# A change to a kernel

A Trainium2 kernel in raw Bass. Each change is traced through the code before it is run; then its result is given, and at the end why.

## The inputs

From the reference program:

~~~python
kernel_name = 'mk_perceiver_d1_seqx_r8_b33bd4'
~~~

The reference program's inputs, by name, type and shape:

~~~text
x: float32 [4, 128, 128]
ctx_1024: float32 [4, 2048, 128]
L0_xattn_w_q: float32 [128, 1024]
L0_xattn_w_k: float32 [128, 1024]
L0_xattn_w_v: float32 [128, 1024]
L0_xattn_w_o: float32 [1024, 128]
L0_attn_W_Q: float32 [8, 128, 16]
L0_attn_W_K: float32 [8, 128, 16]
L0_attn_W_V: float32 [8, 128, 16]
L0_attn_W_G: float32 [128, 128]
L0_attn_W_O: float32 [128, 128]
L0_attn_gn_weight: float32 [128]
L0_attn_gn_bias: float32 [128]
L0_ffn_q_nw: float32 [255, 128]
L0_ffn_q_nb: float32 [255]
L0_ffn_q_w1: float32 [256, 128, 16]
L0_ffn_q_b1: float32 [256, 16]
L0_ffn_q_w2: float32 [256, 16, 128]
L0_ffn_q_b2: float32 [256, 128]
L0_ffn_k_nw: float32 [255, 128]
L0_ffn_k_nb: float32 [255]
L0_ffn_k_w1: float32 [256, 128, 16]
L0_ffn_k_b1: float32 [256, 16]
L0_ffn_k_w2: float32 [256, 16, 128]
L0_ffn_k_b2: float32 [256, 128]
L0_ffn_v_nw: float32 [255, 128]
L0_ffn_v_nb: float32 [255]
L0_ffn_v_w1: float32 [256, 128, 16]
L0_ffn_v_b1: float32 [256, 16]
L0_ffn_v_w2: float32 [256, 16, 128]
L0_ffn_v_b2: float32 [256, 128]
L0_ffn_f_nw: float32 [255, 128]
L0_ffn_f_nb: float32 [255]
L0_ffn_f_w1: float32 [256, 128, 16]
L0_ffn_f_b1: float32 [256, 16]
L0_ffn_f_w2: float32 [256, 16, 128]
L0_ffn_f_b2: float32 [256, 128]
~~~

## The kernel

This version passes the check below. Parts that the changes do not touch are left out, as marked.

~~~python
import concourse.bass as bass
from concourse import mybir
from contextlib import ExitStack
F32 = mybir.dt.float32
F32R = mybir.dt.float32r
BF16 = mybir.dt.bfloat16
I32 = mybir.dt.int32
ALU = mybir.AluOpType
ACT = mybir.ActivationFunctionType
AXX = mybir.AxisListType.X
P = 128
D = 128
B = 4
NK = 2048
H, DH = 16, 64
HEADS = B * H
PAIRS = HEADS // 2
PPB = H // 2
KT = NK // P
CH = 4
KPC = KT // CH
RH, RE = 8, 16
LEAVES, NODES, DEPTH, LW = 256, 255, 8, 16
NCH = LEAVES // P
W1 = D * LW
UP_ROW = W1 + LW
DOWN_ROW = W1 + D
EPS = 1e-5
QSCALE = DH ** -0.5
FSCALE = D ** -0.5
PE_AT = dict(of="PE", xn1_t=42, qk=43, vg=44, score0=45, score1=46, yv=47, gated_t=50, wo=51, xf_t=53,
             logits=54, logits_v=56, paths=55, path_v=57, qk_t=67, att=67.5, attp_t=69, attv=71, y_t=72, logits_f=73,
             path_f=73.5)
ACT_AT = dict(of="ACT", xn1_t=43, vg=45, square=48, gated_t=51, xf_t=54, down0=62, down1=64, down2=68, qk_t=67,
              att=68, attp_t=69, y_t=72, gelu=82, down3=84)
DVE_AT = dict(of="DVE", x1=41, xn1=42, rope=44, silu=45, decay0=46, decay1=47, norm=49, x2=52, xf=53, turns=55, turns_v=57, pick=56,
              pick_v=58, hid0=60, hid1=62, hid2=67, out0=65, out1=66, attmax=68, y=72, turns_f=73,
              pick_f=74, hid3=81)
POOL_AT = dict(of="Pool", root1=41, rope=44, mask_q=44, gain=47, gate=49, root2=52, gather_up01=56, gather_up2=58,
# ... lines 40 to 42 left out
BEFORE_LAST_AT = {
# ... lines 44 to 68 left out
LAST_AT = {
# ... lines 70 to 99 left out
LAST = max(int(u) for t in (PE_AT, ACT_AT, DVE_AT, POOL_AT) for u in t.values() if u != t["of"])
SLOTS = H * (B - 1) + LAST // 2 + 1
WARM = {("logits_f", B - 2): 2, ("path_f", B - 2): 1, ("gated_t", B - 1): 4, ("xf_t", B - 1): 12}
WARM_THIRD, WARM_LAST, WARM_BLOCKS = 18, 3, 5
def steps_at(table, slot, place):
    moved = {B - 2: BEFORE_LAST_AT, B - 1: LAST_AT}
    out = []
    for b in range(B):
        own = {k: u for (engine, k), u in moved.get(b, {}).items() if engine == table["of"]}
        out += [(k, b) for k, u in (table | own).items() if k != "of" and 2 * H * b + u == 2 * slot + place]
    return out
def shares(b, t):
    if b == B - 1:
        return ((0, 10, 0), (7, 10, 0), (7, 10, 0), (8, 8, 4))[t]
    return (0, LW, 0) if (b, t) == (B - 2, 3) else (LW, LW // 2, 0)
def query_pair(slot):
    return (slot + 2) // 2 if slot % 2 == 0 and (slot + 2) // 2 < PAIRS else None
def o_pair(slot):
    return (slot - 5) // 2 if slot % 2 and 0 <= (slot - 5) // 2 < PAIRS else None
def wqk_pair(slot):
    return (slot + 3) // 2 if slot % 2 and (slot + 3) // 2 < PPB else None
DRAIN = [
# ... lines 122 to 125 left out
def ring_items(slot):
    if slot >= HEADS:
        return DRAIN[slot - HEADS] if slot - HEADS < len(DRAIN) else []
    out = [("T", slot - 2, g) for g in range(CH)] if slot >= 2 else []
    if any(pair(slot) is not None for pair in (query_pair, o_pair, wqk_pair)):
        out.append(("X", slot, 0))
    return out
VALUE_PE = {0: ["turn0"], 1: ["join0", "turn1"], 2: ["join1", "turn2"], 3: ["join2"], 4: ["queries"], 6: ["turn3"], 8: ["join3"]}
VALUE_ACT = VALUE_PE | {0: [], 1: ["turn0", "join0", "turn1"]}
FIRST_WARM = 9
VALUE_IN_AV = ("turn0", "turn1", "join1")
BIAS_SLOT, WAYS_SLOT = 18, 20
FIRST_BLOCKS, MORE_BLOCKS = 4, 8
RING, BY_DVE, BY_ACT = {}, {}, {}
# ... lines 140 to 146 left out
RING_ORDER = list(RING)
def program(nc, x, ctx_rows, ctx_t, wq_t, wk_t, w_v, w_o, w_small, xpos, decay, head_mask, gn_wb, node_w,
            node_b, up_rows, down_rows, leaf_ids, ident_in, out):
    es = ExitStack()
    with es:
        def sb(name, shape, dt=F32):
            return es.enter_context(nc.sbuf_tensor(name, shape, dt))
        def pb(name, shape):
            return es.enter_context(nc.psum_tensor(name, shape, F32))
        def sem(name):
            return es.enter_context(nc.semaphore(name))
# ... lines 158 to 191 left out
        qk_ab, qk_x = sb("qk_ab", [P, 4, P]), sb("qk_x", [P, 2, P])
        qk_a, qk_b = qk_ab[:, 0:2, :], qk_ab[:, 2:4, :]
        v_sb, silu = sb("v_sb", [P, D]), sb("silu", [P, D])
        qmask = sb("qmask", [P, RH, P])
        sm = qmask
        gsq = sb("gsq", [P, RH])
        yc, ysq, gate, gated = (qk_ab[:, i, :] for i in range(4))
        gain, shift = sb("gain", [P, D]), qk_x[:, 0, :]
        right = sb("right", [P, 3, NCH, P], BF16)
        hit = sb("hit", [P, 3, LEAVES], BF16)
        chosen = sb("chosen", [P, 4])
        idx = sb("idx", [P, 4], I32)
        leaf = [sb("leaf0", [P, UP_ROW])] + [sb(f"leaf{i}", [P, DOWN_ROW]) for i in (1, 2, 3)] + [sb("leaf4", [P, UP_ROW])]
        prob_room = prob[:].rearrange("p a k -> p (a k)")
        wo = leaf[2][0:DH, 0:H * D].rearrange("p (h n) -> p h n", h=H)
        wv = leaf[3][:, 0:H * DH]
        wv_t = leaf[3][0:DH, H * DH:H * DH + 4 * D].rearrange("p (h n) -> p h n", h=4)
        nb_rows = leaf[4][0:4, 0:LEAVES]
        way_t = leaf[1][:, 0:NCH * LEAVES].rearrange("p (c n) -> p c n", c=NCH)
        tier = leaf[1][:, NCH * LEAVES:NCH * LEAVES + P]
        tally = leaf[1][:, NCH * LEAVES + P:NCH * LEAVES + P + NCH]
        wq_rows, wk_rows = (leaf[i][0:DH, 0:H * D].rearrange("p (h d) -> p h d", h=H) for i in (0, 1))
        def by_head(w):
            return w.rearrange("(h p) d -> p h d", p=DH)
        def by_key_tile(chunk):
            return chunk.rearrange("p (k d) -> p k d", d=D)
        def up_rows_at(b, t):
            return leaf[(0, 1, 4, 0 if b == B - 1 else 2)[t]][:, 0:UP_ROW]
        def down_rows_at(b, t):
            if b == B - 1 and t < 3:
                return (prob_room[:, 0:DOWN_ROW], w_room[:, 0, :], w_room[:, 1, :])[t]
            return leaf[(2, 3, 1, 1 if b == B - 1 else 3)[t]][:]
        hid = sb("hid", [P, 4, LW])
# ... lines 225 to 231 left out
        ys = [y[:]] * (B - 1) + [stage[:, 1, D:2 * D]]
# ... lines 233 to 238 left out
        xf_ps, y_ps, hid_ps = ps_av[:, 0:D], ps_av[:, D:2 * D], ps_ring[:, 0, 0:4 * LW].rearrange("p (t l) -> p t l", t=4)
        def logits_at(b, t):
            if b == B - 1 and t < 3:
                o = (0, 512, 1536)[t]
                return ps_s[:, o:o + NCH * P]
            return ps_rest[b][:, LEAVES * (t % 2):LEAVES * (t % 2 + 1)]
        def sum_at(t):
            o = (0, P, 512, 1024)[t]
            return ps_s[:, o:o + P]
        def paths_at(b, t):
            if b == B - 1 and t < 3:
                return (ps_s[:, 1024:1024 + LEAVES], ps_ring[:, 0, 0:LEAVES], ps_s[:, NK - LEAVES:NK])[t]
            o = LEAVES * (0, 1, 1, 0)[t]
            return ps_rest[b][:, o:o + LEAVES]
        names = """
            ld_x ld_x_rest ld_ident ld_wqk ld_wqk_next warm_ready ld_st0 ld_st1 ld_st2 ld_st3 ld_wv ld_wo ld_rest got_up0 got_up1 got_up2
            got_up3 got_down0 got_down1 got_down2 got_down3 ct_hi_ready c_hi_ready stored
            var_ready rstd_ready eg_plus gate_ready xn_ready xnt_done xnt_ready ld_wqk_rest wqk_done wqk_ready
            q0_done q0_ready ct_split c_split s_done negmax_ready exp_done ring_filled ring_free
            ring_taken block_ready own_ready third_blocks third_sum sum_done v_copied ap_scaled v_weighed v_summed roped root_ready gain_ready scaled group_root ysq_ready wv_centred qmask_last hi_done av_done av_taken dve_link pool_link wv_turned wvt_ready wvo_done wvo_ready xn1_ready xn1t_done
            xn1t_ready gatedt_ready xft_ready qkt_ready apt_ready yt_ready qk_done qk_copied
            qkx_ready qmask_ready vg_done v_ready eg_ready silu_ready rsum_ready sc_done
            sm_ready y_done gated_ready gatedt_done wo_done xf_ready xft_done lg_done turned
            walked picked nb_turned nb_ready ways_built tally_ready ways_turned ways_ready up_ready hid_ready h_ready h_last relu_done xf_copied res_ready v_out_ready gelu_done weighed down_ready leaf_taken ff_pre
            xl_ready idx_ready qkt_done at_done nm_ready ap_ready apt_done yv_done y_ready
            yt_done out_ready""".split()
        S = {n: sem(n) for n in names}
        block = es.enter_context(nc.Block())
        def part(pair, kt):
            return (0, kt) if kt < KT // 2 else (1 + pair % 2, kt - KT // 2)
        def halved(b, t):
            return t != 2
        def h_done(b, t):
            if t == 3:
                return S["gelu_done"], b + 1
            return (S["h_last"], t + 1) if b == B - 1 else (S["h_ready"], 3 * b + t + 1)
        def by_tree(b, t):
            return 3 * b + (t + 1 if b == B - 1 else max(t, 1))
        def variances(b, i):
            return 3 + 3 * b + i
        def value_room(k):
            return ps_av[:] if k in VALUE_IN_AV else ps_m[:]
        def vg_at(b):
            return ps_s[:, 512:1024] if b == B - 1 else ps_m[:]
        def score_at(b, second):
            return ps_s[:, 1024 + 512 * second:1536 + 512 * second] if b == B - 1 else ps_m[:]
        def y_at(b):
            return ps_av[:, 0:P] if b == B - 1 else ps_m[:, 0:P]
        def masked_queries(engine, second):
            hs = slice(4 * second, 4 * second + 4)
            q = qk_x[:, 0:1, :].to_broadcast([P, 4, P])
            own_rows = hmask[:, hs].rearrange("p (h o) -> p h o", o=1).to_broadcast([P, 4, P])
            return engine.tensor_tensor(qmask[:, hs, :], q, own_rows, ALU.mult)
        def store(sp, b):
            sp.wait_ge(S["out_ready"], b + 1)
            sp.dma_start(out[b], done).then_inc(S["stored"], 16)
        @block.sync
        def _(sp):
            def load_ct(i):
                b, c = i // CH, i % CH
                if b:
                    sp.wait_ge(S["c_split"], CH * (b - 1) + c + 1)
                sp.dma_start(stage[:, c, :], ctx_t[b, :, 512 * c:512 * (c + 1)]).then_inc(S[f"ld_st{c}"], 16)
            def load_c(i):
                b, c = i // CH, i % CH
                sp.wait_ge(S["ct_split"], i + 1)
                rows = ctx_rows[b, 512 * c:512 * (c + 1), :]
                sp.dma_start(by_key_tile(stage[:, c, :]), rows.rearrange("(k p) d -> p k d", p=P))\
                    .then_inc(S[f"ld_st{c}"], 16)
# ... lines 308 to 334 left out
            store(sp, B - 1)
            sp.wait_ge(S["stored"], 16 * B)
        @block.tensor
        def _(pe):
            def mm(o, l, r, start=True, stop=True):
                return nc.tensor.matmul(o, l, r, start=start, stop=stop)
            def ring_slot(item):
                i = RING[item]
                if i >= 2:
                    before = RING_ORDER[i - 2]
                    if before in BY_DVE:
                        pe.wait_ge(S["ring_free"], BY_DVE[before])
                    if before in BY_ACT:
                        pe.wait_ge(S["ring_taken"], BY_ACT[before])
                return ps_ring[:, i % 2, :]
            def warm(count):
                for i in range(count):
                    mm(ps_ring[:, 1, :], ways[:, 0, 0:P], ways[:].rearrange("p c n -> p (c n)"))
            def node_logits(b, t, x_t):
                o = logits_at(b, t)
                for c in range(NCH):
                    last = mm(o[:, P * c:P * (c + 1)], nw[:, t, P * c:P * (c + 1)], x_t)
                return last
            def tree_paths(b, t):
                for c in range(NCH):
                    last = mm(paths_at(b, t), right[:, t % 3, c, :], ways[:, c, :], c == 0, c == NCH - 1)
                return last
            def leaf_sum(t, pieces=None):
                rows, n = down_rows_at(B - 1, t), shares(B - 1, t)[1]
                o = sum_at(t)
                def add(block, first=False, last=False):
                    return mm(o, block, ident[:], first, last) if t < 2 else mm(o, ident[:], block, first, last)
                def by_act(first, end):
                    for l in range(first, end):
                        pe.wait_ge(S["block_ready"], 10 * t + l + 1)
                        last = add(rows[:, D * l:D * (l + 1)], False, t < 3 and l == n - 1)
                    return last
# ... lines 372 to 394 left out
            def value_sum(by_pool):
                rows, o = down_rows_at(B - 2, 2), ps_av[:, 2 * P:3 * P]
                if by_pool:
                    pe.wait_ge(S["av_taken"], PAIRS)
                    pe.wait_ge(S["got_down2"], 16 * (B - 1))
                    mm(o, ident[:], rows[:, W1:DOWN_ROW], True, False)
                    pe.wait_ge(S["v_weighed"], 1)
# ... lines 402 to 408 left out
            def third_sum():
                rows, o = down_rows_at(B - 2, 3), ps_m[:, 2 * P:3 * P]
                pe.wait_ge(S["res_ready"], B - 1)
                mm(o, ident[:], res[B - 2], True, False)
                warm(WARM_THIRD)
                pe.wait_ge(S["got_down3"], 16 * (B - 1))
                mm(o, ident[:], rows[:, W1:DOWN_ROW], False, False)
                for l in range(shares(B - 2, 3)[1]):
                    pe.wait_ge(S["third_blocks"], l + 1)
                    last = mm(o, ident[:], rows[:, D * l:D * (l + 1)], False, l == shares(B - 2, 3)[1] - 1)
                last.then_inc(S["third_sum"], 1)
            def turn_ways():
                pe.wait_ge(S["nb_ready"], 1)
                pe.wait_ge(S["tally_ready"], 1)
                for c in range(NCH):
                    for half_no in range(NCH):
                        at = P * (NCH * c + half_no)
                        last = nc.tensor.transpose(ps_m[:, at:at + P], way_t[:, half_no, P * c:P * (c + 1)], ident[:])
                last.then_inc(S["ways_turned"], 1)
            def turn_biases():
                pe.wait_ge(S["ld_rest"], 16 * 8)
                pe.wait_ge(S["wvo_ready"], 4)
                pe.wait_ge(S["ways_built"], 1)
                for c in range(NCH):
                    last = nc.tensor.transpose(ps_m[:, 4 * c:4 * c + 4], nb_rows[:, P * c:P * (c + 1)], ident[0:4, 0:4])
                last.then_inc(S["nb_turned"], 1)
# ... lines 435 to 573 left out
            def transposes(n, g):
                pe.wait_ge(S["exp_done"], 2 * n + g // 2 + 1)
                o = ring_slot(("T", n, g))
                for i in range(KPC):
                    k = (KPC * g + i) * P
                    last = nc.tensor.transpose(o[:, i * P:(i + 1) * P], prob[:, n % 2, k:k + P], ident[:])
                last.then_inc(S["ring_filled"], 1)
            def context_half(pair, half_no):
                b = pair // PPB
                pe.wait_ge(S["ring_free"], BY_DVE[("T", 2 * pair + 1, 2 * half_no + 1)])
                if pair % PPB == 0:
                    pe.wait_ge(S["c_split"], CH * b + 2 * (half_no + 1))
                if half_no == 0 and pair >= 1:
                    pe.wait_ge(S["av_taken"], pair)
                context_quarter(pair, 2 * half_no)
                context_quarter(pair, 2 * half_no + 1).then_inc(S["av_done"], 1)
            def context_quarter(pair, quarter):
                for kt in range(KPC * quarter, KPC * (quarter + 1)):
                    pp, row = part(pair, kt)
                    first, end = kt == 0, kt == KT - 1
                    mm(ps_av[:, 0:2 * P], c_hi[:, kt, :], pt_hi[:, pp, row, :], first, False)
                    mm(ps_av[:, 0:2 * P], c_hi[:, kt, :], pt_lo[:, pp, row, :], False, False)
                    last = mm(ps_av[:, 0:2 * P], c_lo[:, kt, :], pt_hi[:, pp, row, :], False, end)
                return last
            def queries(pair, o):
                for j in range(2):
                    last = mm(o[:, j * P:(j + 1) * P], wqk[:, (2 * pair + j) % H, :], xn_t[:, pair // PPB, :])
                return last
            def outputs(pair, o):
                pe.wait_ge(S["av_taken"], pair + 1)
                for j in range(2):
                    last = mm(o[:, j * P:(j + 1) * P], av_sb[:, j * P:(j + 1) * P], wvo[:, (2 * pair + j) % H, :])
                return last
# ... lines 607 to 629 left out
            def wqk_products(pair, o):
                for j in range(2):
                    last = mm(o[:, j * D:(j + 1) * D], wq_rows[:, 2 * pair + j, :], wk_rows[:, 2 * pair + j, :])
                return last
# ... lines 634 to 734 left out
        def _(act):
            def rest(k, b):
# ... lines 737 to 760 left out
                elif k == "vg":
# ... lines 762 to 767 left out
                    act.wait_ge(S["eg_ready"], b + 1)
                    nc.scalar.add(silu[:], silu[:], 1.0).then_inc(S["eg_plus"], 1)
                elif k == "square":
                    act.wait_ge(S["y_done"], b + 1)
# ... lines 772 to 794 left out
                elif k == "y_t":
                    act.wait_ge(S["yt_done"], b + 1)
                    nc.scalar.copy(tr[:, 1, :], m[:, P:2 * P]).then_inc(S["yt_ready"], 1)
                    if b == B - 1:
                        act.wait_ge(S["yv_done"], b + 1)
                        nc.scalar.copy(ys[b], y_ps).then_inc(S["y_ready"], 1)
                elif k == "gelu":
                    if b < B - 1:
                        act.wait_ge(S["hid_ready"], 4 * b + 4)
                    else:
                        act.wait_ge(S["ff_pre"], 1)
                    nc.scalar.activation(hid[:, 3, :], hid[:, 3, :], ACT.Gelu).then_inc(S["gelu_done"], 1)
            def down_part(b, t, first, end):
                if first == 0:
                    act.wait_ge(*h_done(b, t))
                    act.wait_ge(S[f"got_down{t}"], 16 * (b + 1))
                w = down_rows_at(b, t)
                for l in range(first, end):
# ... lines 813 to 816 left out
                    elif (b, t) == (B - 2, 3):
                        last.then_inc(S["third_blocks"], 1)
                if end == shares(b, t)[1] and b < B - 1 and (b, t) != (B - 2, 3):
                    last.then_inc(S["weighed"], 1)
            def upper_pt(n, g):
                i = RING[("T", n, g)]
                act.wait_ge(S["ring_filled"], i + 1)
                pp, row = part(n // 2, KPC * g)
                nc.scalar.copy(pt_hi[:, pp, row:row + KPC, P * (n % 2):P * (n % 2 + 1)],
                               ps_ring[:, i % 2, :].rearrange("p (k q) -> p k q", k=KPC)).then_inc(S["hi_done"], 1)
            def take_context(pair):
                act.wait_ge(S["av_done"], 2 * pair + 2)
                nc.scalar.copy(av_sb[:], ps_av[:, 0:2 * P]).then_inc(S["av_taken"], 1)
            def upper_ct(i):
                b, c = i // CH, i % CH
                act.wait_ge(S[f"ld_st{c}"], 16 * (2 * b + 1))
                if b:
                    act.wait_ge(S["s_done"], CH * (H * b - 1) + c + 1)
                nc.scalar.copy(ct_hi[:, 512 * c:512 * (c + 1)], stage[:, c, :]).then_inc(S["ct_hi_ready"], 1)
            def upper_c(i):
                b, c = i // CH, i % CH
                act.wait_ge(S[f"ld_st{c}"], 16 * (2 * b + 2))
                if b:
                    act.wait_ge(S["av_done"], 2 * PPB * b - 1 + c // 2)
                nc.scalar.copy(c_hi[:, KPC * c:KPC * (c + 1), :], by_key_tile(stage[:, c, :]))\
                    .then_inc(S["c_hi_ready"], 1)
            act.dma_start(wq_rows[:, 0:2, :], by_head(wq_t)[:, 0:2, :]).then_inc(S["ld_wqk"], 16)
            act.dma_start(ident[:], ident_in).then_inc(S["ld_ident"], 16)
            act.dma_start(wq_rows[:, 2:4, :], by_head(wq_t)[:, 2:4, :]).then_inc(S["ld_wqk_next"], 16)
            act.dma_start(wk_rows[:, 2:4, :], by_head(wk_t)[:, 2:4, :]).then_inc(S["ld_wqk_next"], 16)
            def wqk_scaled(first, count, src):
                return nc.scalar.activation(wqk[:, first:first + count, :], src.rearrange("p (h d) -> p h d", d=D),
                                            ACT.Copy, scale=QSCALE)
# ... lines 850 to 954 left out
        def _(dve):
            links = [0]
            his = [0]
            def link(ins):
                links[0] += 1
                ins.then_inc(S["dve_link"], 1)
                dve.wait_ge(S["dve_link"], links[0])
            def tt(o, a, b_, op):
                return nc.vector.tensor_tensor(o, a, b_, op)
            def statistics(src):
                link(nc.vector.bn_stats(st6[:, 0, :], src))
                link(nc.vector.bn_aggr(mv[:, 0, :], st6[:, 0, :]))
            def normalised(dst, src, column):
                return nc.vector.tensor_scalar(dst, src, mv[:, 0, 0:1], rstd[:, column:column + 1],
                                               ALU.subtract, ALU.mult)
            def turns(b, t, count, m):
                lg = m.rearrange("p (t c n) -> p t c n", t=count, c=NCH)
                o, bias = right[:, t % 3:t % 3 + count], nb[:].rearrange("p c (t o) -> p t c o", o=1)[:, t:t + count]
                return tt(o, bias.to_broadcast([P, count, NCH, P]), lg, ALU.is_lt)
            def pick(b, t):
                dve.wait_ge(S["walked"], by_tree(b, t))
                return nc.vector.scalar_tensor_tensor(hit[:, t % 3], paths_at(b, t), -0.5, lid[:].rearrange("p e k -> p (e k)"),
                                                      ALU.is_gt, ALU.mult, accum_out=chosen[:, t:t + 1])\
                    .then_inc(S["picked"], 1)
            def first_product(t):
                n = shares(B - 1, t)[0]
                w = up_rows_at(B - 1, t)[:, D * n:W1].rearrange("p (l d) -> p l d", d=D)
                src = (xf_ps if t < 3 else y_ps).rearrange("p (o d) -> p o d", o=1).to_broadcast([P, LW - n, D])
                dve.wait_ge(S[f"got_up{t}"], 16 * B)
                if t < 3:
                    dve.wait_ge(S["xf_copied"], 1)
                else:
                    dve.wait_ge(S["yv_done"], B)
                link(tt(w, w, src, ALU.mult))
            def own_blocks(b):
                rows, own = down_rows_at(b, 3), shares(b, 3)[2]
                dve.wait_ge(S["got_down3"], 16 * (b + 1))
                dve.wait_ge(*h_done(b, 3))
                w = rows[:, D * (LW - own):W1].rearrange("p (l d) -> p l d", d=D)
                h = hid[:, 3, LW - own:LW].rearrange("p (l o) -> p l o", o=1).to_broadcast([P, own, D])
                tt(w, w, h, ALU.mult).then_inc(S["own_ready"], 1)
            def hidden_layer(b, t):
                rows = up_rows_at(b, t)
                w = rows[:, 0:W1].rearrange("p (l d) -> p l d", l=LW)
                n = shares(b, t)[0]
                if (b, t) == (B - 2, 3):
                    src = y[:].rearrange("p (o d) -> p o d", o=1).to_broadcast([P, LW, D])
                    dve.wait_ge(S["got_up3"], 16 * (b + 1))
                    link(tt(w, w, src, ALU.mult))
                    link(nc.vector.reduce_sum(hid[:, 3, :], w, axis=AXX))
                    tt(hid[:, 3, :], hid[:, 3, :], rows[:, W1:UP_ROW], ALU.add).then_inc(S["hid_ready"], 1)
                    return
                if b < B - 1:
                    dve.wait_ge(S["up_ready"], 4 * b + t + 1)
                    w = w[:, :, 0:D // 2] if halved(b, t) else w
                    nc.vector.reduce_sum(hid[:, t, :], w, axis=AXX).then_inc(S["hid_ready"], 1)
                    return
                first_product(t)
                link(nc.vector.reduce_sum(hid_ps[:, t, n:LW], w[:, n:LW, :], axis=AXX))
                if n:
                    dve.wait_ge(S["up_ready"], 4 * b + t - 1)
                    link(nc.vector.reduce_sum(hid_ps[:, t, 0:n], w[:, 0:n, :], axis=AXX))
                if t < 3:
                    link(tt(hid_ps[:, t, :], hid_ps[:, t, :], rows[:, W1:UP_ROW], ALU.add))
                    nc.vector.tensor_scalar_max(hid[:, t, :], hid_ps[:, t, :], 0.0).then_inc(S["h_last"], 1)
                else:
                    dve.wait_ge(S["third_blocks"], shares(B - 2, 3)[1])
                    tt(hid[:, t, :], hid_ps[:, t, :], rows[:, W1:UP_ROW], ALU.add).then_inc(S["ff_pre"], 1)
            def leaf_output(b, t):
                rows = down_rows_at(b, t)
                dve.wait_ge(S["down_ready"], 2 * b + t + 1)
                by_channel = rows[:, 3 * W1 // 4:DOWN_ROW].rearrange("p (l d) -> p d l", d=D)
                nc.vector.reduce_sum(tree[:, t, :], by_channel, axis=AXX).then_inc(S["leaf_taken"], 1)
            def groups(ap):
                return ap.rearrange("p (h v) -> p h v", h=RH)
            def rest(k, b):
                m, tr, xn1 = ps_rest[b], transposed[b], normed[b]
                if k == "x1":
                    dve.wait_ge(S["ring_free"], BY_DVE[("X", H * b + 2 * PPB + 3, 0)])
                    statistics(x_sb[:, b, :])
# ... lines 1035 to 1040 left out
                elif k == "rope":
# ... lines 1042 to 1044 left out
                    if b == B - 1:
                        dve.wait_ge(S["roped"], b + 1)
                        tt(qk_x[:], qk_a, qk_b, ALU.add).then_inc(S["qkx_ready"], 1)
                        dve.wait_ge(S["qkx_ready"], b + 1)
                        masked_queries(nc.vector, 0).then_inc(S["qmask_last"], 1)
# ... lines 1050 to 1053 left out
                elif k in ("decay0", "decay1"):
                    second = int(k == "decay1")
                    dve.wait_ge(S["sc_done"], 2 * b + second + 1)
                    hs = slice(4 * second, 4 * second + 4)
                    tt(sm[:, hs, :], score_at(b, second).rearrange("p (h n) -> p h n", h=4), dec[:, hs, :], ALU.mult)\
                        .then_inc(S["sm_ready"], 1)
                elif k == "norm":
# ... lines 1061 to 1063 left out
                    dve.wait_ge(S["gain_ready"], b + 1)
                    tt(yc, y_at(b), gain[:], ALU.mult).then_inc(S["scaled"], 1)
                elif k == "gate":
                    bc = rstd[:].rearrange("p (h o) -> p h o", o=1).to_broadcast([P, RH, RE])
# ... lines 1068 to 1070 left out
                    dve.wait_ge(S["silu_ready"], b + 1)
                    tt(gated, gated, shift, ALU.add).then_inc(S["gated_ready"], 1)
                elif k == "x2":
                    dve.wait_ge(S["wo_done"], b + 1)
# ... lines 1075 to 1079 left out
                    nc.vector.scalar_tensor_tensor(var[:, 2:3], mv[:, 0, 1:2], D / (D - 1.0), var[:, 1:2], ALU.mult,
                                                   ALU.mult).then_inc(S["var_ready"], 1)
                elif k == "xf":
                    dve.wait_ge(S["root_ready"], 3 * b + 3)
# ... lines 1084 to 1118 left out
                elif k == "y":
                    dve.wait_ge(S["ap_ready"], b + 1)
                    link(nc.vector.reciprocal(att_r[:], att_sum[:]))
                    if b == B - 1:
                        nc.vector.tensor_scalar_mul(xn1, xn1, att_r[:]).then_inc(S["ap_scaled"], 1)
                        return
                    dve.wait_ge(S["yv_done"], b + 1)
                    nc.vector.scalar_tensor_tensor(ys[b], m[:, 0:P], att_r[:], xf[:], ALU.mult, ALU.add)\
                        .then_inc(S["y_ready"], 1)
            def first_statistics(first, end):
                for t in range(first, end):
                    links[0] += 1
                    nc.vector.bn_stats(st6[:, t, :], x_sb[:, t, :]).then_inc(S["dve_link"], 1)
                dve.wait_ge(S["dve_link"], links[0])
                for t in range(first, end):
                    links[0] += 1
                    nc.vector.bn_aggr(mv[:, t, :], st6[:, t, :]).then_inc(S["dve_link"], 1)
                dve.wait_ge(S["dve_link"], links[0])
                nc.vector.tensor_scalar_add(var[:, first:end], mv[:, first:end, 1], EPS).then_inc(S["var_ready"], 1)
            def first_norms(first, end):
                for t in range(first, end):
                    last = nc.vector.tensor_scalar(qmask[:, t, :], x_sb[:, t, :], mv[:, t, 0:1], rstd[:, t:t + 1],
                                                   ALU.subtract, ALU.mult)
                last.then_inc(S["xn_ready"], 1)
# ... lines 1143 to 1148 left out
            dve.wait_ge(S["hi_done"], 1)
            tt(q_lo[:, 0, :], ps_m[:, 2 * P:4 * P], q_hi[:, 0, :].bitcast(F32), ALU.subtract).then_inc(S["q0_ready"], 1)
            his[0] = 1
            def lower(n, g):
                i = RING[("T", n, g)]
                his[0] += 1
                dve.wait_ge(S["hi_done"], his[0])
                pp, row = part(n // 2, KPC * g)
                at = (slice(None), pp, slice(row, row + KPC), slice(P * (n % 2), P * (n % 2 + 1)))
                tt(pt_lo[at], ps_ring[:, i % 2, :].rearrange("p (k q) -> p k q", k=KPC), pt_hi[at].bitcast(F32),
                   ALU.subtract).then_inc(S["ring_free"], 1)
            def max_half(n, e):
                dve.wait_ge(S["s_done"], CH * n + 2 * e + 2)
                links[0] += 1
                nc.vector.reduce_max(chunk_max[:, n % 2, e:e + 1], ps_s[:, 1024 * e:1024 * (e + 1)], axis=AXX)\
                    .then_inc(S["dve_link"], 1)
            def centre_values():
                dve.wait_ge(S["ld_rest"], 16 * 8)
                w = wsm[:, 4, :]
                link(nc.vector.reduce_sum(gsq[:], groups(w), axis=AXX))
                link(nc.vector.tensor_scalar_mul(gsq[:], gsq[:], 1.0 / RE))
                mean = gsq[:].rearrange("p (h o) -> p h o", o=1).to_broadcast([P, RH, RE])
                link(tt(groups(w), groups(w), mean, ALU.subtract))
                nc.vector.tensor_scalar_mul(gn[:, 0, :], gn[:, 0, :], RE ** 0.5).then_inc(S["wv_centred"], 1)
            def tally_ways():
                dve.wait_ge(S["ways_built"], 1)
                link(nc.vector.reduce_sum(tally, way_t[:, :, 0:NODES], axis=AXX))
                nc.vector.tensor_scalar(way_t[:, :, NODES], tally, -0.5, -0.5 * DEPTH, ALU.mult, ALU.add)\
                    .then_inc(S["tally_ready"], 1)
            def add_output(pair, x_slot):
# ... lines 1179 to 1188 left out
                nc.vector.scalar_tensor_tensor(mine, ps_ring[:, i % 2, P:2 * P], rsum[:, 2 * pair + 1:2 * pair + 2],
                                               mine, ALU.mult, ALU.add).then_inc(S["ring_free"], 1)
            def weights(pair):
                two = slice(2 * pair, 2 * pair + 2)
                dve.wait_ge(S["exp_done"], 4 * pair + 4)
                link(nc.vector.reduce_sum(sum_all[:, two], sums[:, two, :], axis=AXX))
                nc.vector.reciprocal(rsum[:, two], sum_all[:, two]).then_inc(S["rsum_ready"], 1)
# ... lines 1196 to 1252 left out
        def _(pool):
            links = [0]
            def link(ins):
                links[0] += 1
                ins.then_inc(S["pool_link"], 1)
                pool.wait_ge(S["pool_link"], links[0])
            def root(column, n, src, sign=-1):
                return nc.gpsimd.tensor_tensor(rstd[:, column:column + n], src, half[:, int(sign > 0), 0:n], ALU.pow)
            def split_ct(i):
                c = i % CH
                o = slice(512 * c, 512 * (c + 1))
                pool.wait_ge(S["ct_hi_ready"], i + 1)
                nc.gpsimd.tensor_tensor(ct_lo[:, o], stage[:, i % CH, :], ct_hi[:, o].bitcast(F32), ALU.subtract)\
                    .then_inc(S["ct_split"], 1)
            def split_c(i):
                c = i % CH
                o = slice(KPC * c, KPC * (c + 1))
                pool.wait_ge(S["c_hi_ready"], i + 1)
                nc.gpsimd.tensor_tensor(c_lo[:, o, :], by_key_tile(stage[:, c, :]), c_hi[:, o, :].bitcast(F32),
                                        ALU.subtract)\
                    .then_inc(S["c_split"], 1)
            def gather_up(b, t):
                nc.gpsimd.indirect_dma_start(
                    out=up_rows_at(b, t), out_offset=None, in_=up_rows[t],
                    in_offset=bass.IndirectOffsetOnAxis(ap=idx[:, t:t + 1], axis=0),
                ).then_inc(S[f"got_up{t}"], 16)
            def gather_down(b, t):
                nc.gpsimd.indirect_dma_start(
                    out=down_rows_at(b, t), out_offset=None, in_=down_rows[t],
                    in_offset=bass.IndirectOffsetOnAxis(ap=idx[:, t:t + 1], axis=0),
                ).then_inc(S[f"got_down{t}"], 16)
            def up(b, t):
                n = shares(b, t)[0]
                src = (xf[:] if t < 3 else ys[b]).rearrange("p (o d) -> p o d", o=1).to_broadcast([P, n, D])
                pool.wait_ge(S[f"got_up{t}"], 16 * (b + 1))
                rows = up_rows_at(b, t)
                w = rows[:, 0:n * D].rearrange("p (l d) -> p l d", l=n)
                weigh = nc.gpsimd.tensor_tensor(w, w, src, ALU.mult)
                if b < B - 1:
                    link(weigh)
                    if halved(b, t):
                        link(nc.gpsimd.tensor_tensor(w[:, :, 0:D // 2], w[:, :, 0:D // 2], w[:, :, D // 2:D], ALU.add))
                    nc.gpsimd.tensor_tensor(w[:, :, 0], w[:, :, 0], rows[:, W1:UP_ROW], ALU.add)\
                        .then_inc(S["up_ready"], 1)
                else:
                    weigh.then_inc(S["up_ready"], 1)
            def relu(b, t):
                pool.wait_ge(S["hid_ready"], 4 * b + t + 1)
                nc.gpsimd.tensor_scalar_max(hid[:, t, :], hid[:, t, :], 0.0).then_inc(S["h_ready"], 1)
            def weigh(b, t):
                _, lo, others = shares(b, t)
# ... lines 1304 to 1322 left out
            def fold(b, t):
                rows = down_rows_at(b, t)
                pool.wait_ge(S["weighed"], 4 * b + t + 1)
                folded = nc.gpsimd.tensor_tensor(rows[:, W1 // 2:W1], rows[:, W1 // 2:W1], rows[:, 0:W1 // 2], ALU.add)
                if t < 2:
                    link(folded)
                    nc.gpsimd.tensor_tensor(rows[:, 3 * W1 // 4:W1], rows[:, 3 * W1 // 4:W1], rows[:, W1 // 2:3 * W1 // 4],
                                            ALU.add).then_inc(S["down_ready"], 1)
                else:
                    link(folded)
            def deep_fold(b, t):
                rows = down_rows_at(b, t)
                if t == 3 and b >= 1:
                    pool.wait_ge(S["stored"], 16 * b)
                for n in (W1 // 4, W1 // 8):
                    link(nc.gpsimd.tensor_tensor(rows[:, W1 - n:W1], rows[:, W1 - n:W1], rows[:, W1 - 2 * n:W1 - n],
                                                 ALU.add))
                link(nc.gpsimd.tensor_tensor(rows[:, W1 - D:W1], rows[:, W1 - D:W1], rows[:, W1 - 2 * D:W1 - D], ALU.add))
                o, done_sem = (tree[:, 2, :], S["v_out_ready"]) if t == 2 else (done, S["out_ready"])
                nc.gpsimd.tensor_tensor(o, rows[:, W1 - D:W1], rows[:, W1:DOWN_ROW], ALU.add).then_inc(done_sem, 1)
            def gather(b, t):
                pool.wait_ge(S["picked"], 4 * b + t + 1)
                nc.gpsimd.tensor_copy(idx[:, t:t + 1], chosen[:, t:t + 1]).then_inc(S["idx_ready"], 1)
                pool.wait_ge(S["idx_ready"], 4 * b + t + 1)
                gather_up(b, t)
            def build_ways():
                pool.wait_ge(S["ring_filled"], RING[("X", 11, 0)] + 1)
                link(nc.gpsimd.memset(way_t, 0.0))
                above = ident[:]
                at = 0
                for level in range(DEPTH - 1, 0, -1):
                    n, first = 1 << (level - 1), (1 << level) - 1
                    pairs = above.rearrange("p (n e) -> p n e", e=2)
                    for c in range(NCH):
                        nc.gpsimd.tensor_tensor(way_t[:, c, first + n * c:first + n * (c + 1)], pairs[:, :, 1],
# ... lines 1358 to 1363 left out
            def rest(k, b):
# ... lines 1365 to 1369 left out
                elif k == "rope" and not last:
                    pool.wait_ge(S["roped"], b + 1)
                    nc.gpsimd.tensor_tensor(qk_x[:], qk_a, qk_b, ALU.add).then_inc(S["qkx_ready"], 1)
                elif k == "mask_q":
                    pool.wait_ge(S["qkx_ready"], b + 1)
                    masked_queries(nc.gpsimd, 0)
                    masked_queries(nc.gpsimd, 1).then_inc(S["qmask_ready"], 1)
                elif k == "gain":
# ... lines 1378 to 1381 left out
                    link(nc.gpsimd.tensor_tensor(silu[:], gate, silu[:], ALU.mult))
                    nc.gpsimd.tensor_tensor(gain[:], silu[:], gn[:, 0, :], ALU.mult).then_inc(S["gain_ready"], 1)
                    nc.gpsimd.tensor_tensor(shift, silu[:], gn[:, 1, :], ALU.mult).then_inc(S["silu_ready"], 1)
                elif k == "gate":
                    pool.wait_ge(S["var_ready"], variances(b, 1))
# ... lines 1387 to 1394 left out
                    pool.wait_ge(S["silu_ready"], b + 1)
                    nc.gpsimd.tensor_tensor(gated, gated, shift, ALU.add).then_inc(S["gated_ready"], 1)
                elif k == "root2":
                    pool.wait_ge(S["var_ready"], variances(b, 2))
# ... lines 1399 to 1401 left out
                elif k == "gather_up01" and last:
                    gather(b, 0)
                    pool.wait_ge(S["picked"], 4 * b + 3)
                    nc.gpsimd.tensor_copy(idx[:, 1:3], chosen[:, 1:3]).then_inc(S["idx_ready"], 2)
                    pool.wait_ge(S["idx_ready"], 4 * b + 3)
                    gather_up(b, 1)
                    pool.wait_ge(S["ring_filled"], RING[("T", HEADS - 1, CH - 1)] + 1)
# ... lines 1409 to 1430 left out
                elif k == "res":
                    pool.wait_ge(S["y_ready"], b + 1)
                    nc.gpsimd.tensor_tensor(res[b], ys[b], x2[:], ALU.add).then_inc(S["res_ready"], 1)
                elif k[:4] == "relu":
                    if b < B - 1:
                        relu(b, int(k[4]))
                elif k[:5] == "weigh":
                    if (b, k) != (B - 2, "weigh3"):
                        weigh(b, int(k[5]))
                elif k in ("out2", "out3"):
                    if b < B - 1 and (b, k) != (B - 2, "out3"):
                        deep_fold(b, int(k[3]))
                elif k[:4] == "fold":
                    if b < B - 1 and (b, k) != (B - 2, "fold3"):
                        fold(b, int(k[4]))
                elif k[:2] == "up":
                    if (b, k) not in ((B - 2, "up3"), (B - 1, "up0")):
                        up(b, int(k[2]))
            nc.gpsimd.memset(ways[:], 1.0).then_inc(S["warm_ready"], 1)
            nc.gpsimd.memset(nw[:, :, NODES:LEAVES], 0.0)
            nc.gpsimd.memset(nb_rows[:, NODES:LEAVES], 1.0)
            nc.gpsimd.memset(half[:, 0, :], -0.5).then_inc(S["pool_link"], 1)
            link(nc.gpsimd.memset(half[:, 1, :], 0.5))
            links[0] += 1
            pool.wait_ge(S["pool_link"], links[0])
            pool.wait_ge(S["var_ready"], 1)
            root(0, 1, var[:, 0:1]).then_inc(S["rstd_ready"], 1)
            for c in range(CH):
                split_ct(c)
# ... lines 1460 to 1478 left out
def _xpos_tables(np):
# ... lines 1480 to 1487 left out
    sign = np.tile(np.array([-1.0, 1.0], f), half)
    out = []
    for trig, sg in ((cos, None), (sin, sign)):
        for sc in (scale, (f(1.0) / scale).astype(f)):
            t = np.repeat((trig * sc).astype(f), 2, axis=-1)
            t = t if sg is None else t * sg[None, :]
            out.append(np.tile(t.T, (RH, 1)))
    return np.ascontiguousarray(np.stack(out, 1).astype(f))
def _decay(np):
    f = np.float32
    lo, hi = np.log(1.0 / 32.0), np.log(1.0 / 512.0)
    gam = (f(1.0) - np.exp(np.linspace(lo, hi, RH).astype(f)).astype(f)).astype(f)
    n, m = np.arange(P)[None, :], np.arange(P)[:, None]
    e = (n - m).astype(f)[None] * np.log(gam).astype(f)[:, None, None]
    d = np.where((n >= m)[None], np.exp(np.minimum(e, 0)), 0.0).astype(f)
    return np.ascontiguousarray(d.transpose(1, 0, 2))
def kernel(**inputs):
# ... lines 1505 to 1514 left out
    def rows(t, n):
        w = g[f"L0_ffn_{t}_w{n}"]
        w = (w.transpose(0, 2, 1) if n == 1 else w).reshape(LEAVES, W1)
        return np.concatenate([w, g[f"L0_ffn_{t}_b{n}"]], 1)
# ... lines 1519 to 1541 left out
    ap = {k[:-5]: nc.dram_tensor(k, v.shape, mb.dt.from_np(v.dtype), kind="ExternalInput").ap()
          for k, v in arrays.items()}
    out = nc.dram_tensor("out_dram", (B, P, D), mb.dt.float32, kind="ExternalOutput").ap()
    up_rows, down_rows = ([ap.pop(f"{way}_{t}") for t in trees] for way in ("up", "down"))
    program(nc, up_rows=up_rows, down_rows=down_rows, out=out, **ap)
# ... lines 1547 to 1549 left out
~~~

## The check

Each version is built for the chip and then run in the instruction-level simulator with its race detector on. The run must end, and the outputs must be finite and agree with the reference within bounds. A version can fail by a data race, a semaphore race, a deadlock, NaN or inf, wrong values, a read of memory that it has not written, or a refusal by the build. The simulator fills memory that was never written with NaN and refuses most reads of bytes that still belong to an earlier tile. The race detector takes semaphore waits and drains, with what follows from them, as order. Queue order serves between TensorE's matmuls and transposes, except in the row-tile case below; on another engine it does not order a compute instruction's write after an earlier compute instruction's read, whatever the distance. It also counts as data races, when nothing orders them, two engines on one PSUM bank and 32-partition quadrant, reads included; two matmuls from different row tiles of one tiling mode into one bank and quadrant; and two Pool instructions in which different Q7 cores both read or both write the same 16 partitions, the cores being counted from each operand's start partition. A wait on an engine's compute instruction covers its earlier compute instructions. Most reads of SBUF or PSUM bytes last written under another tensor's name are refused, padding included.

## Change 1, to the kernel above

~~~diff
--- before.py
+++ after.py
@@ -201,6 +201,7 @@
         hit = sb("hit", [P, 3, LEAVES], BF16)
         chosen = sb("chosen", [P, 4])
         idx = sb("idx", [P, 4], I32)
+        idx_half = sb("idx_half", [P, 2], I32)
         leaf = [sb("leaf0", [P, UP_ROW])] + [sb(f"leaf{i}", [P, DOWN_ROW]) for i in (1, 2, 3)] + [sb("leaf4", [P, UP_ROW])]
         prob_room = prob[:].rearrange("p a k -> p (a k)")
         wo = leaf[2][0:DH, 0:H * D].rearrange("p (h n) -> p h n", h=H)
@@ -252,7 +253,7 @@
             return ps_rest[b][:, o:o + LEAVES]
         names = """
             ld_x ld_x_rest ld_ident ld_wqk ld_wqk_next warm_ready ld_st0 ld_st1 ld_st2 ld_st3 ld_wv ld_wo ld_rest got_up0 got_up1 got_up2
-            got_up3 got_down0 got_down1 got_down2 got_down3 ct_hi_ready c_hi_ready stored
+            got_up3 got_first got_second half_ready got_down0 got_down1 got_down2 got_down3 ct_hi_ready c_hi_ready stored
             var_ready rstd_ready eg_plus gate_ready xn_ready xnt_done xnt_ready ld_wqk_rest wqk_done wqk_ready
             q0_done q0_ready ct_split c_split s_done negmax_ready exp_done ring_filled ring_free
             ring_taken block_ready own_ready third_blocks third_sum sum_done v_copied ap_scaled v_weighed v_summed roped root_ready gain_ready scaled group_root ysq_ready wv_centred qmask_last hi_done av_done av_taken dve_link pool_link wv_turned wvt_ready wvo_done wvo_ready xn1_ready xn1t_done
@@ -993,6 +994,19 @@
                 w = rows[:, D * (LW - own):W1].rearrange("p (l d) -> p l d", d=D)
                 h = hid[:, 3, LW - own:LW].rearrange("p (l o) -> p l o", o=1).to_broadcast([P, own, D])
                 tt(w, w, h, ALU.mult).then_inc(S["own_ready"], 1)
+            def halves_of_last(w):
+                src = y_ps.rearrange("p (o d) -> p o d", o=1).to_broadcast([P, LW // 4, D])
+                dve.wait_ge(S["yv_done"], B)
+                for first, got in ((0, "got_first"), (LW // 2, "got_second")):
+                    own = slice(first + LW // 4, first + LW // 2)
+                    dve.wait_ge(S[got], 16)
+                    link(tt(w[:, own, :], w[:, own, :], src, ALU.mult))
+                    link(nc.vector.reduce_sum(hid_ps[:, 3, own], w[:, own, :], axis=AXX))
+                    if first == 0:
+                        dve.wait_ge(S["up_ready"], 4 * (B - 1) + 3)
+                        link(nc.vector.reduce_sum(hid_ps[:, 3, 0:LW // 4], w[:, 0:LW // 4, :], axis=AXX))
+                dve.wait_ge(S["up_ready"], 4 * (B - 1) + 4)
+                link(nc.vector.reduce_sum(hid_ps[:, 3, LW // 2:3 * LW // 4], w[:, LW // 2:3 * LW // 4, :], axis=AXX))
             def hidden_layer(b, t):
                 rows = up_rows_at(b, t)
                 w = rows[:, 0:W1].rearrange("p (l d) -> p l d", l=LW)
@@ -1009,17 +1023,18 @@
                     w = w[:, :, 0:D // 2] if halved(b, t) else w
                     nc.vector.reduce_sum(hid[:, t, :], w, axis=AXX).then_inc(S["hid_ready"], 1)
                     return
+                if t == 3:
+                    halves_of_last(w)
+                    dve.wait_ge(S["third_blocks"], shares(B - 2, 3)[1])
+                    tt(hid[:, t, :], hid_ps[:, t, :], rows[:, W1:UP_ROW], ALU.add).then_inc(S["ff_pre"], 1)
+                    return
                 first_product(t)
                 link(nc.vector.reduce_sum(hid_ps[:, t, n:LW], w[:, n:LW, :], axis=AXX))
                 if n:
                     dve.wait_ge(S["up_ready"], 4 * b + t - 1)
                     link(nc.vector.reduce_sum(hid_ps[:, t, 0:n], w[:, 0:n, :], axis=AXX))
-                if t < 3:
-                    link(tt(hid_ps[:, t, :], hid_ps[:, t, :], rows[:, W1:UP_ROW], ALU.add))
-                    nc.vector.tensor_scalar_max(hid[:, t, :], hid_ps[:, t, :], 0.0).then_inc(S["h_last"], 1)
-                else:
-                    dve.wait_ge(S["third_blocks"], shares(B - 2, 3)[1])
-                    tt(hid[:, t, :], hid_ps[:, t, :], rows[:, W1:UP_ROW], ALU.add).then_inc(S["ff_pre"], 1)
+                link(tt(hid_ps[:, t, :], hid_ps[:, t, :], rows[:, W1:UP_ROW], ALU.add))
+                nc.vector.tensor_scalar_max(hid[:, t, :], hid_ps[:, t, :], 0.0).then_inc(S["h_last"], 1)
             def leaf_output(b, t):
                 rows = down_rows_at(b, t)
                 dve.wait_ge(S["down_ready"], 2 * b + t + 1)
@@ -1276,11 +1291,26 @@
                     out=up_rows_at(b, t), out_offset=None, in_=up_rows[t],
                     in_offset=bass.IndirectOffsetOnAxis(ap=idx[:, t:t + 1], axis=0),
                 ).then_inc(S[f"got_up{t}"], 16)
+            def gather_up_half(b, t, second):
+                half_rows = up_rows[t].rearrange("n (h c) -> (n h) c", h=2)
+                o = slice(UP_ROW // 2 * second, UP_ROW // 2 * (second + 1))
+                pool.wait_ge(S["half_ready"], second + 1)
+                nc.gpsimd.indirect_dma_start(
+                    out=up_rows_at(b, t)[:, o], out_offset=None, in_=half_rows,
+                    in_offset=bass.IndirectOffsetOnAxis(ap=idx_half[:, second:second + 1], axis=0),
+                ).then_inc(S["got_second" if second else "got_first"], 16)
             def gather_down(b, t):
                 nc.gpsimd.indirect_dma_start(
                     out=down_rows_at(b, t), out_offset=None, in_=down_rows[t],
                     in_offset=bass.IndirectOffsetOnAxis(ap=idx[:, t:t + 1], axis=0),
                 ).then_inc(S[f"got_down{t}"], 16)
+            def up_halves(b):
+                src = ys[b].rearrange("p (o d) -> p o d", o=1).to_broadcast([P, LW // 4, D])
+                pool.wait_ge(S["y_ready"], b + 1)
+                for first, got in ((0, "got_first"), (LW // 2, "got_second")):
+                    pool.wait_ge(S[got], 16)
+                    w = up_rows_at(b, 3)[:, D * first:D * (first + LW // 4)].rearrange("p (l d) -> p l d", d=D)
+                    nc.gpsimd.tensor_tensor(w, w, src, ALU.mult).then_inc(S["up_ready"], 1)
             def up(b, t):
                 n = shares(b, t)[0]
                 src = (xf[:] if t < 3 else ys[b]).rearrange("p (o d) -> p o d", o=1).to_broadcast([P, n, D])
@@ -1342,6 +1372,15 @@
                 nc.gpsimd.tensor_tensor(o, rows[:, W1 - D:W1], rows[:, W1:DOWN_ROW], ALU.add).then_inc(done_sem, 1)
             def gather(b, t):
                 pool.wait_ge(S["picked"], 4 * b + t + 1)
+                if (b, t) == (B - 1, 3):
+                    for second in range(2):
+                        nc.gpsimd.tensor_scalar(idx_half[:, second:second + 1], chosen[:, t:t + 1], 2.0, float(second), ALU.mult,
+                                                ALU.add).then_inc(S["half_ready"], 1)
+                    gather_up_half(b, t, 0)
+                    gather_up_half(b, t, 1)
+                    nc.gpsimd.tensor_copy(idx[:, t:t + 1], chosen[:, t:t + 1]).then_inc(S["idx_ready"], 1)
+                    pool.wait_ge(S["idx_ready"], 4 * b + t + 1)
+                    return
                 nc.gpsimd.tensor_copy(idx[:, t:t + 1], chosen[:, t:t + 1]).then_inc(S["idx_ready"], 1)
                 pool.wait_ge(S["idx_ready"], 4 * b + t + 1)
                 gather_up(b, t)
@@ -1444,7 +1483,9 @@
                     if b < B - 1 and (b, k) != (B - 2, "fold3"):
                         fold(b, int(k[4]))
                 elif k[:2] == "up":
-                    if (b, k) not in ((B - 2, "up3"), (B - 1, "up0")):
+                    if (b, k) == (B - 1, "up3"):
+                        up_halves(b)
+                    elif (b, k) not in ((B - 2, "up3"), (B - 1, "up0")):
                         up(b, int(k[2]))
             nc.gpsimd.memset(ways[:], 1.0).then_inc(S["warm_ready"], 1)
             nc.gpsimd.memset(nw[:, :, NODES:LEAVES], 0.0)
~~~

### Trace

1. The hunks in order.
   - `idx_half`, a new SBUF tile [P, 2] I32.
   - Three new semaphores: `got_first`, `got_second`, `half_ready`.
   - DVE `halves_of_last(w)`: multiplies two quarters of leaf row 3 and sums all four; touches `w`, `y_ps`, `hid_ps[:, 3, :]`, `yv_done`, `up_ready`, `got_first`, `got_second`.
   - `hidden_layer`: the `t == 3` case of the last batch goes to the new function; `t < 3` keeps its tail unconditionally.
   - Pool `gather_up_half`: two indirect loads of 1032 columns each into `up_rows_at(b, t)`.
   - Pool `up_halves`: two products replacing one `up`, each with an increment of `up_ready`.
   - `gather` for (3, 3): computes `idx_half`, issues both halves, then makes `idx`.
   - Pool `rest`: (3, "up3") goes to `up_halves`.

2. Tile and semaphores. `idx_half` adds 8 bytes per partition. The names list holds 129 semaphores before and 132 after, below the 256 on the core, of which some are reserved. Likely nothing follows from either.

3. Index values. `chosen[:, 3:4]` is written by the pick on DVE, and Pool waits `S["picked"]` for 4 * 3 + 3 + 1 = 16 first. The new `tensor_scalar` gives 2 * leaf and 2 * leaf + 1, at most 511, exact in fp32, stored as I32. The view `"n (h c) -> (n h) c"` with h = 2 turns [256, 2064] into [512, 1032] with row step 1032, so index 2 * leaf + h names half h of that leaf. All operands are in SBUF, legal for Pool. Are the index bytes written before the DMA reads them? `pool.wait_ge(S["half_ready"], second + 1)` precedes each load; the increments to 1 and 2 come from two Pool instructions in queue order, so value 1 belongs to column 0 and value 2 to column 1. Closed.

4. Destination. `up_rows_at(3, 3)` is `leaf[0][:, 0:2064]`, which also served (3, 0). Can a half overwrite rows that DVE still uses for t = 0? The load comes after the `picked` wait for 16, and that wait on DVE's pick covers its earlier instructions. The tables that place `hid0` are partly left out. The printed base table puts `hid0` at 60 and `pick_f` at 74, but the rows moved for the last batch are unseen. The old load stood behind the same `picked` wait, so this change drops no order there. The halves write columns 0 to 1031 and 1032 to 2063, disjoint, with one semaphore each.

5. Coverage of lanes by the halves. 1032 = 8 * 128 + 8, so the first load brings lanes 0 to 7 and eight columns of lane 8. The second brings the rest of lane 8, lanes 9 to 15, and the 16 biases at 2048 to 2063.
   - DVE trip `first = 0`: own lanes 4:8, columns 512 to 1023, after `got_first`. All arrived.
   - DVE trip `first = 8`: own lanes 12:16, columns 1536 to 2047, after `got_second`. All arrived.
   - Pool trip `first = 0`: columns 0 to 511 after `got_first`.
   - Pool trip `first = 8`: columns 1024 to 1535; the split lane 8 needs both loads, and Pool has by then waited on both.
   
   The lane sets of DVE and Pool are disjoint. The bias read by the last `tt` follows the `got_second` wait. No fault here.

6. `got_up3`. It no longer reaches 16 * 4 = 64 for the last batch. The two printed waits for that value were in `first_product(3)` and `up(3, 3)`, neither of which is called now. The (2, 3) case still waits 48, which the loads of batches 0 to 2 supply. Whether an unprinted line waits 64 cannot be said.

7. `up_ready`, counted by hand. `up` increments it once per call.
   - b = 0, t = 0 to 3: values 1 to 4.
   - b = 1, t = 0 to 3: values 5 to 8.
   - b = 2: `up3` is excluded by `(B - 2, "up3")`, so t = 0, 1, 2 give 9, 10, 11.
   - b = 3: `up0` is excluded by `(B - 1, "up0")`, so `up1` gives 12 and `up2` gives 13.
   - b = 3, old `up3`: 14.
   
   The passing constants agree. `dve.wait_ge(S["up_ready"], 4 * b + t - 1)` asks 12 for t = 1, 13 for t = 2, and asked 14 for t = 3. For b = 2, t = 2 the wait `4 * b + t + 1` is 11, also equal.
   
   New `up_halves(3)`: the first product brings the value to 14, the second to 15.

8. Waits on it in `halves_of_last`. First: `dve.wait_ge(S["up_ready"], 4 * (B - 1) + 3)` is 12 + 3 = 15. Second: `4 * (B - 1) + 4` is 16. Does anything reach 16? The two excluded calls lower the total by two, while the new split adds one: 4 + 4 + 3 + 2 + 2 = 15. The last value is 15. The first wait is met late, only after Pool's second product; the second wait is never met.

9. Could an unprinted line supply a sixteenth increment? `weigh`, `drain`, `value_products` and parts of `rest` are partly left out. An extra increment before the old `up3` would have let the wait of 14 pass one call too early, while Pool was still writing lanes 0 to 7, a race that the passing version cannot have had. Only an increment placed after `up3`, serving no printed wait, would rescue it, and no printed line has one.

10. Does the late first wait hang in itself? Pool needs `y_ready` 4, `got_first` and `got_second`, none of which comes from the stalled point on DVE. ACT raises `y_ready` after `yv_done`. So Pool reaches 15 and DVE passes the first wait, finishes lanes 0 to 3, does lanes 12 to 15, and stops at 16.

11. What hangs behind it. `ff_pre` is incremented by the `tt` after `halves_of_last`, and ACT's `gelu` for b = 3 waits `S["ff_pre"]` 1. `gelu_done` then stays short of 4, `h_done(3, 3)` is not met, the down products do not run, and `sp.wait_ge(S["stored"], 16 * B)` cannot end.

12. The other tail. For t = 0, 1, 2 the unconditional `link(tt(...))` and `tensor_scalar_max` match the old `t < 3` branch. `idx_ready` for (3, 3) still reaches 16 (12, then 13, 15, 16), so the wait there is met.

13. Weighing. Loads, lane ranges and index arithmetic close. The count of `up_ready` ends at 15 against a wait for 16, on every schedule, and no printed line adds the missing one. The forecast is that DVE waits for ever in the last batch's fourth tree and the run does not end.

Verdict before the run: it deadlocks (chance of passing: 4 in 100).

### Result

The version deadlocked.

~~~text
DeadlockException: Deadlock detected!
simulate(): machine quiescent with 42 timeline(s) still parked — deadlock:
  core 0 I-134: parked on SemWait { wait: SyncWait { sync_type: semaphore, id: 231, ant_name: Some("out_ready"), wait_mode: sem_ge_imm, wait_value: Some(4), wait_reg: None }, receive_overhead_ns: 0 }
  core 0 I-5062: parked on SemWait { wait: SyncWait { sync_type: semaphore, id: 147, ant_name: Some("block_ready"), wait_mode: sem_ge_imm, wait_value: Some(31), wait_reg: None }, receive_overhead_ns: 29 }
  core 0 I-6326: parked on SemWait { wait: SyncWait { sync_type: semaphore, id: 220, ant_name: Some("ff_pre"), wait_mode: sem_ge_imm, wait_value: Some(1), wait_reg: None }, receive_overhead_ns: 8 }
[cut]
~~~

## Trying a fix

Steps 7, 8 and 11 found it: `up_ready` ends at 15. The printed part of the cut message fits: `ff_pre` 1 stalls ACT, hence `block_ready` 31 on PE and `out_ready` 4 on SP. The waits must ask 14 and 15, after Pool's first and second product.

~~~diff
--- before.py
+++ after.py
@@ -1004,7 +1004,7 @@
                     link(nc.vector.reduce_sum(hid_ps[:, 3, own], w[:, own, :], axis=AXX))
                     if first == 0:
-                        dve.wait_ge(S["up_ready"], 4 * (B - 1) + 3)
+                        dve.wait_ge(S["up_ready"], 4 * (B - 1) + 2)
                         link(nc.vector.reduce_sum(hid_ps[:, 3, 0:LW // 4], w[:, 0:LW // 4, :], axis=AXX))
-                dve.wait_ge(S["up_ready"], 4 * (B - 1) + 4)
+                dve.wait_ge(S["up_ready"], 4 * (B - 1) + 3)
                 link(nc.vector.reduce_sum(hid_ps[:, 3, LW // 2:3 * LW // 4], w[:, LW // 2:3 * LW // 4, :], axis=AXX))
             def hidden_layer(b, t):
~~~

With 14 and 15 each DVE sum of Pool's lanes waits for exactly the product that wrote them, and both values are reached. The lower first wait lets DVE read lanes 0 to 3 while Pool multiplies lanes 8 to 11, which are disjoint. The remaining risk is a fault that the stall hid, such as a left-out wait for `got_up3` at 64 or the order around `y_ps`. No printed line shows one, so a pass is likely. Chance of passing: 85 in 100.

The patched version passed the check.

The pass confirms that 14 and 15 are reached and that no unseen wait for `got_up3` 64 stops the run; it was not run on a chip. The patch cures the fault: each DVE sum waits for the Pool product it reads, and the split in halves stays whole. The links to `block_ready` and `out_ready` were inferred, since the last batch's increments of both stand in left-out lines. No other printed wait needs mending.

## Why change 1 failed

A wait for at least a count can pass only if the increments that do not themselves depend on that wait add up to at least that count. Before the change, `4 * b + t - 1` = 14 already left out the two excluded calls, and one `up` made one product and one increment. Splitting it moves the total up by one only.

A chip would hang too: the Trainium skill's page on hangs names an unsatisfiable set of semaphore waits as a cause.

The trace in hindsight. The forecast was right, by the right cause. Steps 7 and 8 decided it, and their counts hold on recount.

Step 9 rested on left-out lines (whether another line raises `up_ready`); the deadlock with a wait for 16 and the pass of the patched version with 14 and 15 settle that doubt. Step 11's chain agrees with the printed waits, though part of it runs through left-out lines; the sync engine parks at `out_ready` 4, before the `stored` wait which the step named. Step 6's doubt, an unseen wait for `got_up3` 64, is settled by the pass.

To carry over. When one counted step is split in two, recount the semaphore from its first increment, with every excluded call left out, and check each wait constant against the value after the step that the wait needs.
